# A change to a kernel

A Trainium2 kernel in Tile for eight cores. Each change is traced through the code before it is run; then its result is given, and at the end why.

## The inputs

From the reference program:

~~~python
kernel_name = 'mk_prb_d2_jaxref_r4_4eaf77'
~~~

The reference program's inputs, by name, type and shape, before any split over the cores:

~~~text
L0_attn_x: bfloat16 [8, 512, 256]
L0_attn_W_qkv: bfloat16 [256, 768]
L0_attn_b_qkv: bfloat16 [768]
L0_ffn_centroids: bfloat16 [8, 256]
L0_ffn_ln_g: bfloat16 [8, 256]
L0_ffn_ln_b: bfloat16 [8, 256]
L0_ffn_w1: bfloat16 [8, 1024, 256]
L0_ffn_b1: bfloat16 [8, 1024]
L0_ffn_w2: bfloat16 [8, 256, 1024]
L0_ffn_b2: bfloat16 [8, 256]
L1_attn_Wqkv_w: bfloat16 [768, 256]
L1_attn_Wqkv_b: bfloat16 [768]
L1_attn_conv_w: bfloat16 [256, 256, 3]
L1_attn_conv_b: bfloat16 [256]
L1_attn_out_w: bfloat16 [256, 256]
L1_attn_out_b: bfloat16 [256]
L1_ffn_U1: bfloat16 [256, 64]
L1_ffn_V1: bfloat16 [64, 1024]
L1_ffn_b1: bfloat16 [1024]
L1_ffn_U2: bfloat16 [1024, 64]
L1_ffn_V2: bfloat16 [64, 256]
L1_ffn_b2: bfloat16 [256]
~~~

## The kernel

This version passes the check below. Parts that the changes do not touch are left out, as marked.

~~~python
import struct
from concourse import mybir
import concourse.bass as bass
F32 = mybir.dt.float32
BF = mybir.dt.bfloat16
I32 = mybir.dt.int32
U32 = mybir.dt.uint32
F16 = mybir.dt.float16
AF = mybir.ActivationFunctionType
ALU = mybir.AluOpType
AX = mybir.AxisListType
NEG = -1e30
SHIFT0 = 30.0
CAP = 112
# ... lines 15 to 22 stand in the diff
def fill(eng, ap, bits):
    return eng.memset(ap.bitcast(F32), struct.unpack("<f", struct.pack("<HH", bits, bits))[0])
B_ONE, B_M30 = 0x3F80, 0xC1F0
def bcast(ap, n):
    return ap.unsqueeze(2).to_broadcast([ap.shape[0], ap.shape[1], n])
class Plan:
    def __init__(self, pools):
        self.free = dict(P=0.0, V=0.0, A=0.0, G=0.0)
        self.slots = {k: [0.0] * n for k, n in pools.items()}
        self.count = {k: 0 for k in pools}
        self.done = {}
        self.items = []
    def add(self, name, fn, deps=(), after=(), pe=0.0, post=(), pool=None, prio=0, lat=0.0):
        self.items.append((name, fn, tuple(deps), tuple(after), pe, tuple(post), pool, prio, lat))
    def start(self, it):
        name, fn, deps, after, pe, post, pool, prio, lat = it
        t = 0.0
# ... lines 40 to 47 stand in the diff
        while self.items:
            best = []
            for i, it in enumerate(self.items):
                if all(d in self.done for d in it[2]) and all(d in self.done for d in it[3]):
                    best.append((self.start(it), -it[7], i))
            lo = min(b[0] for b in best)
            t, _, i = min((b for b in best if b[0] <= lo + 0.2), key=lambda b: (b[1], b[2]))
            name, fn, deps, after, pe, post, pool, prio, lat = self.items.pop(i)
            fn()
            if pe:
                t += pe + 0.03
                self.free["P"] = t
            for e, d in post:
# ... lines 61 to 68 stand in the diff
    PE, V, A, G = nc.tensor, nc.vector, nc.scalar, nc.gpsimd
    out = outs[0]
    lp = nc.allow_low_precision("bf16 tiles")
    lp.__enter__()
    order = tc.manual_schedule(engines={mybir.EngineType.PE, mybir.EngineType.DVE, mybir.EngineType.Activation, mybir.EngineType.Pool})
    order.__enter__()
    def nosync(later, earlier):
        tc.add_manual_dep(
            later.ins, earlier.ins.name,
            mybir.DependencyInfo(mybir.DependencyClass.NoSync, mybir.DependencyReason.DATA),
            reason="order")
# ... lines 80 to 88 stand in the diff
        nc.sync.dma_start(out=x[:, 0:2, :], in_=xin[:, 0:2, :])
        nc.scalar.dma_start(out=x[:, 2:4, :], in_=xin[:, 2:4, :])
        cen = cp.tile([8, 256], BF, name="cen")
        nc.sync.dma_start(out=cen[:], in_=ins["L0_ffn_centroids"][:, :])
        w0 = cp.tile([128, 2, 768], BF, name="w0")
        nc.scalar.dma_start(out=w0[:], in_=ins["L0_attn_W_qkv"].rearrange("(k p) n -> p k n", p=128))
# ... lines 95 to 101 stand in the diff
                in_=src.rearrange("(g h d) -> g h d", g=n, h=4))
# ... lines 103 to 113 stand in the diff
        nc.sync.dma_start(out=rows[R_LB:R_LB + 2, :], in_=ins["L0_ffn_ln_b"][bass.ds(pid, 1), :].rearrange("e (k p) -> (e k) p", p=128))
        nc.sync.dma_start(out=rows[R_B1:R_B1 + 8, :], in_=ins["L0_ffn_b1"][bass.ds(pid, 1), :].rearrange("e (k p) -> (e k) p", p=128))
        def row_bc(name, src):
            t = cp.tile([128, 256], BF, name=name)
# ... lines 118 to 120 left out
        w1n = cp.tile([128, 8, 256], BF, name="w1n")
        nc.sync.dma_start(out=w1n[:], in_=ins["L0_ffn_w1"][bass.ds(pid, 1), :, :].rearrange("e (t p) d -> p (e t) d", p=128))
        w2n = cp.tile([128, 2, 1024], BF, name="w2n")
        nc.sync.dma_start(out=w2n[:], in_=ins["L0_ffn_w2"][bass.ds(pid, 1), :, :].rearrange("e (t p) f -> p (e t) f", p=128))
        b2e = row_bc("b2e", ins["L0_ffn_b2"][bass.ds(pid, 1), :].rearrange("e d -> (e d)"))
# ... lines 126 to 132 left out
        v1 = cp.tile([64, 1024], BF, name="v1")
# ... lines 134 to 149 left out
        ident = cp.tile([128, 128], BF, name="ident")
        G.affine_select(out=ident[:], in_=ones[:], pattern=[[1, 128]], compare_op=ALU.is_equal, fill=0.0, base=0, channel_multiplier=-1)
# ... lines 152 to 158 left out
        G.affine_select(out=earlier[:], in_=ones[:], pattern=[[1, 128]], compare_op=ALU.is_gt, fill=0.0, base=0, channel_multiplier=-1)
        slots = cp.tile([128, 8 * CAP], F16, name="slots")
        G.iota(slots[:], pattern=[[1, 8 * CAP]], base=0, channel_multiplier=0, allow_small_or_imprecise_dtypes=True)
        xT = wk.tile([128, 2, 512], BF, name="xT")
        vec = cp.tile([128, NR], F32, name="vec")
# ... lines 164 to 167 left out
        for hb in range(2):
            tp = ps_m.tile([128, 2, 256], BF, tag="m", name="tpr")
            for i in range(2):
                for k in range(2):
# ... lines 172 to 178 stand in the diff
            for t in (2 * hb, 2 * hb + 1):
                V.bn_stats(out=st[:, t, :], in_=x[:, t, :])
# ... lines 181 to 183 left out
        V.tensor_scalar(out=ve[:], in0=mv[:, :, 1], scalar1=EPS, scalar2=None, op0=ALU.add)
        ve2 = wk.tile([128, 4], F32, name="ve2")
        V.tensor_scalar(out=ve2[:], in0=mv[:, :, 1], scalar1=1.0 + EPS, scalar2=EPS * EPS, op0=ALU.mult, op1=ALU.add)
        rstd = wk.tile([128, 4], F32, name="rstd")
        G.tensor_tensor(out=rstd[:], in0=ve[:], in1=mhalf[:], op=ALU.pow)
        s2 = wk.tile([128, 4], F32, name="s2")
# ... lines 190 to 196 stand in the diff
            for k in range(2):
                PE.matmul(pr[:, t, :], lhsT=xT[:, k, t * 128:(t + 1) * 128], rhs=cT[:, k, :], start=(k == 0), stop=(k == 1))
        csum = wk.tile([128, 8], F32, name="csum")
        V.tensor_copy(csum[:], pcs[:])
        aff = wk.tile([128, 4, 8], F32, name="aff")
        muc = wk.tile([128, 4, 8], F32, name="muc")
        V.tensor_tensor(out=muc[:], in0=bcast(mv[:, :, 0], 8), in1=csum[:].unsqueeze(1).to_broadcast([128, 4, 8]), op=ALU.mult)
        V.tensor_tensor(out=aff[:], in0=pr[:], in1=muc[:], op=ALU.subtract)
        mx = wk.tile([128, 4], F32, name="mx")
        V.tensor_reduce(out=mx[:], in_=aff[:], axis=AX.X, op=ALU.max)
        eq = wk.tile([128, 4, 8], F32, name="eq")
        V.tensor_tensor(out=eq[:], in0=aff[:], in1=bcast(mx[:], 8), op=ALU.is_equal)
        xn = wk.tile([128, 4, 256], BF, name="xn")
        nmr = wk.tile([128, 4], F32, name="nmr")
        V.scalar_tensor_tensor(out=nmr[:], in0=mv[:, :, 0], scalar=-1.0, in1=rstd[:], op0=ALU.mult, op1=ALU.mult)
        for t in range(2):
            A.activation(out=xn[:, t, :], in_=x[:, t, :], func=AF.Identity, bias=nmr[:, t:t + 1], scale=rstd[:, t:t + 1])
        V.tensor_tensor(out=eq[:], in0=eq[:], in1=desc[:], op=ALU.mult)
        cm = wk.tile([128, 4], F32, name="cm")
        V.tensor_reduce(out=cm[:], in_=eq[:], axis=AX.X, op=ALU.max)
        oh = wk.tile([128, 4, 8], BF, name="oh")
        V.tensor_tensor(out=oh[:], in0=desc[:], in1=bcast(cm[:], 8), op=ALU.is_equal)
# ... lines 219 to 221 left out
        tp = ps_m.tile([128, 2, 512], BF, tag="m", name="tpx")
# ... lines 223 to 235 left out
        V.tensor_scalar(out=hn[:, 0, :], in0=x[:, 0, :], scalar1=mv[:, 0, 0:1], scalar2=s2[:, 0:1], op0=ALU.subtract, op1=ALU.mult)
        pos = wk.tile([128, 4, 8], F32, name="pos")
        V.tensor_tensor(out=pos[:], in0=pc[:], in1=oh[:], op=ALU.mult)
        ixs = wk.tile([128, 4], F32, name="ixs")
        V.tensor_reduce(out=ixs[:], in_=pos[:], axis=AX.X, op=ALU.add)
        S = wk.tile([128, 4, 8, CAP], BF, tag="b1", name="S")
# ... lines 242 to 249 left out
        kT = wk.tile([128, 4, 512], BF, name="kT0")
        def proj0(g, ek=V, eq_=A):
# ... lines 252 to 263 left out
        def projv(t):
            p = ps_m.tile([128, 256], F32, tag="m", name="pv")
            for k in range(2):
                PE.matmul(p[:], lhsT=xnT[:, k, t * 128:(t + 1) * 128], rhs=w0[:, k, 512:768], start=(k == 0), stop=(k == 1))
            V.tensor_tensor(out=v32[:, t, :, 0:16], in0=p[:].rearrange("p (h d) -> p h d", d=16), in1=bv0[:].rearrange("p (h d) -> p h d", d=16), op=ALU.add)
# ... lines 269 to 281 left out
        with tc.collective(replica_groups=ALL8, shared_outs=[recv[:]], sems=1) as cc:
            inc = cc.remote_dma_broadcast_einops(
                recv.rearrange("p r k c -> p r (k c)"), disp.rearrange("p s k c -> p s (k c)"),
                remote_sem=cc.sems[0], rearrange="R P S F -> S P R F")
            cc.wait_inc(cc.sems[0], inc, acquire=[recv[:]])
        zl = wk.tile([128, 4], F32, name="zl")
        V.tensor_tensor(out=zl[:], in0=mx[:], in1=rstd[:], op=ALU.mult)
        alpha = wk.tile([128, 4], F32, name="alpha")
        A.activation(out=alpha[:], in_=zl[:], func=AF.Tanh, bias=0.0, scale=0.5)
        V.tensor_scalar(out=alpha[:], in0=alpha[:], scalar1=0.5, scalar2=0.5, op0=ALU.mult, op1=ALU.add)
        ixm = wk.tile([128, 4], F32, name="ixm")
        V.tensor_scalar(out=ixm[:], in0=ixs[:], scalar1=float(8 * CAP - 1), scalar2=None, op0=ALU.min)
# ... lines 294 to 296 left out
        w1T = wk.tile([128, 2, 1024], BF, name="w1T")
# ... lines 298 to 332 stand in the diff
        G.memset(hot[:, 0, 4:32], 1.0)
        spread = cp.tile([128, 2, 4, 2, 16], BF, name="spread")
        idq = ident.rearrange("p (c s) -> p c s", s=32)
# ... lines 336 to 338 left out
        ctx1 = wk.tile([128, 2, 514], BF, name="ctx1")
        G.memset(ctx1[:, :, 0:1], 0.0)
        G.memset(ctx1[:, :, 513:514], 0.0)
        obs = cp.tile([128, 256], F32, name="obs")
        G.tensor_tensor(out=obs[:], in0=ob[:], in1=fb2[:], op=ALU.add)
# ... lines 344 to 346 left out
        rh = wk.tile([128, 2, 8, CAP], BF, name="rh")
        hT = wk.tile([128, 8, 8, CAP], BF, tag="b2", name="hT")
# ... lines 349 to 364 stand in the diff
                o0[g] = ps_o.tile([128, 512], F32, tag="o", name="o0")
            for hh in range(4):
                PE.matmul(o0[g][32 * hh:32 * hh + 32, :], lhsT=v32[:, kt, 4 * g + hh, :], rhs=Ps0[g, kt, hh % 2][:, hh // 2, :],
                          start=(kt == 0), stop=(kt == 3), skip_group_check=True)
        def norm0(g):
            T = pp.tile([128, 16, 32], F32, tag="T0", bufs=2, name="T0")
            V.transpose(out=T[:], in_=o0[g][:].rearrange("p (j m) -> p m j", m=16))
            V.reciprocal(out=rd0[:, g, :], in_=T[:, :, 16])
            V.tensor_tensor(out=at[:, g, :].rearrange("p (m d) -> p m d", d=16), in0=T[:, :, 0:16], in1=bcast(rd0[:, g, :], 16), op=ALU.mult)
            G.tensor_tensor(out=rx[:, g, :], in0=rx[:, g, :], in1=at[:, g, :], op=ALU.add)
        def proj0_one(g, isq):
            p = ps_m.tile([128, 512], F32, tag="m", name="pqk")
            dst, off, bias = (qT, 0, R_Q0) if isq else (kT, 512, R_K0)
            for k in range(2):
# ... lines 379 to 395 stand in the diff
                         after=[("v0", g, kt - 1)] if kt else ([("v0", g - 1, 3)] if g else []), pe=640 * COL, prio=4)
            plan.add(("n0", g), lambda g=g: norm0(g), deps=[("v0", g, 3)], post=[("V", 1.3), ("G", 0.5)], prio=5)
        def ew1(k):
            tp = ps_m.tile([128, 8, 128], BF, tag="m", name="tw1")
            for f in range(8):
                PE.transpose(tp[:, f, :], w1n[:, f, k * 128:(k + 1) * 128], ident[:])
            V.tensor_copy(w1T[:, k, :], tp[:].rearrange("p f c -> p (f c)"))
        def ew2(h):
            tp = ps_m.tile([128, 4, 2, 128], BF, tag="m", name="tw2")
            for f in range(4):
                for k in range(2):
                    PE.transpose(tp[:, f, k, :], w2n[:, k, (4 * h + f) * 128:(4 * h + f + 1) * 128], ident[:])
            V.tensor_copy(w2T[:, 4 * h:4 * h + 4, :], tp[:].rearrange("p f k c -> p f (k c)"))
# ... lines 409 to 411 left out
        def ffn1(ch, f):
            p = ps_m.tile([128, 4, CAP], F32, tag="m", name="pf1")
            for k in range(2):
                PE.matmul(p[:], lhsT=w1T[:, k, f * 128:(f + 1) * 128], rhs=rh[:, k, ch * 4:ch * 4 + 4, :], start=(k == 0), stop=(k == 1))
            V.tensor_scalar(out=hT[:, f, ch * 4:ch * 4 + 4, :], in0=p[:], scalar1=vec[:, R_B1 + f:R_B1 + f + 1], scalar2=0.0, op0=ALU.add, op1=ALU.max)
        def ffn2(r):
            p = ps_m.tile([CAP, 256], F32, tag="m", name="pf2")
            for f in range(8):
                PE.matmul(p[:], lhsT=hT[:, f, r, :], rhs=w2T[:, f, :], start=(f == 0), stop=(f == 7))
            V.tensor_tensor(out=ysend[:, r, :], in0=p[:], in1=b2e[0:CAP, :], op=ALU.add)
        def send_back():
            yret3 = yret[:, :].rearrange("(r p) d -> p r d", p=CAP)
            with tc.collective(replica_groups=ALL8, shared_outs=[yret3], sems=1) as cc:
                inc = cc.remote_dma_broadcast_einops(
                    yret3, ysend[:], remote_sem=cc.sems[0], rearrange="R P S F -> S P R F")
                cc.wait_inc(cc.sems[0], inc, acquire=[yret3])
# ... lines 428 to 461 stand in the diff
                for i in range(2):
# ... lines 463 to 472 stand in the diff
        rs1 = wk.tile([128, 4], F32, name="rs1")
        xn1 = wk.tile([128, 4, 256], BF, name="xn1")
        xn1T = wk.tile([128, 2, 512], BF, name="xn1T")
        def l1_stats(t):
            V.scalar_tensor_tensor(out=x1[:, t, :], in0=yg[t][:], scalar=alpha[:, t:t + 1], in1=rx[:, t, :], op0=ALU.mult, op1=ALU.add)
            V.bn_stats(out=st1[:, t, :], in_=x1[:, t, :])
            V.bn_aggr(out=mv1[:, t, :], in_=st1[:, t, :])
        def l1_rstd(hb):
            a, b = 2 * hb, 2 * hb + 2
            V.tensor_scalar(out=ve1[:, a:b], in0=mv1[:, a:b, 1], scalar1=EPS, scalar2=None, op0=ALU.add)
            G.tensor_tensor(out=rs1[:, a:b], in0=ve1[:, a:b], in1=mhalf[:, a:b], op=ALU.pow)
        def l1_norm(t):
            V.tensor_scalar(out=xn1[:, t, :], in0=x1[:, t, :], scalar1=mv1[:, t, 0:1], scalar2=rs1[:, t:t + 1], op0=ALU.subtract, op1=ALU.mult)
        def l1_bias(t):
            G.tensor_tensor(out=x1[:, t, :], in0=x1[:, t, :], in1=obs[:], op=ALU.add)
        def l1_trans(hb):
            tp = ps_m.tile([128, 2, 256], BF, tag="m", name="tp1")
            for i in range(2):
# ... lines 491 to 516 stand in the diff
                                in1=bv1[:].rearrange("p (c b d) -> p c b d", b=2, d=16)[:, :, b, :], op=ALU.add)
        for t in range(4):
            plan.add(("x1", t), lambda t=t: l1_stats(t), deps=[("yg", t), ("n0", t)], post=[("V", 1.0)], prio=9)
        for hb in range(2):
            ts = (2 * hb, 2 * hb + 1)
            plan.add(("rs", hb), lambda hb=hb: l1_rstd(hb), deps=[("x1", t) for t in ts], post=[("V", 0.1), ("G", 0.6)], prio=9)
# ... lines 523 to 578 stand in the diff
                    acc[qb] = (ps_o.tile([128, 2, 256], F32, tag="o", name="num"), ps_o.tile([128, 256], F32, tag="o", name="den"))
                num, den = acc[qb]
                P = Ps[qb, g, pi, blk]
                for kt, c0, q0, n in segments(qb, blk):
                    fin = kt == (1 if qb == 0 else 3)
                    for dn in range(2):
                        for i, hh in enumerate(PAIRS[pi]):
                            h = 4 * g + hh
                            c, o, b = (h % 8) // 2, h // 8, h % 2
                            if dn == 0:
                                PE.matmul(num[32 * c:32 * c + 32, o, q0:q0 + n], lhsT=v4[:, kt, h // 2, b, :], rhs=P[:, i, c0:c0 + n],
# ... lines 590 to 595 left out
            def Fa(qb):
                num, den = acc[qb]
                denS = pp.tile([128, 256], F32, tag="denS", bufs=1, name="denS")
                A.copy(denS[:], den[:])
                numS = pp.tile([128, 2, 256], F32, tag="numS", bufs=2, name="numS")
                A.copy(numS[:], num[:])
                fin_[qb] = denS, numS
            def Fb(qb):
                rdn = pp.tile([128, 256], BF, tag="rdn", bufs=2, name="rdn")
                V.reciprocal(out=rdn[:], in_=fin_[qb][0][:])
                fin_[qb] += (rdn,)
            def Fc(qb):
                denS, numS, rdn = fin_[qb]
                lo = col0 + 256 * qb
                rb = ps_m.tile([128, 2, 256], F32, tag="m", name="rb")
                for o in range(2):
                    PE.matmul(rb[:, o, :], lhsT=spread[:, o].rearrange("p c b d -> p (c b d)"), rhs=rdn[:], start=True, stop=True)
# ... lines 613 to 630 stand in the diff
                    for pi in range(2):
# ... lines 632 to 661 stand in the diff
        def lr1():
            p = ps_m.tile([64, 512], F32, tag="m", name="pp1")
            for k in range(2):
                PE.matmul(p[:], lhsT=u1[:, k, :], rhs=xn1T[:, k, :], start=(k == 0), stop=(k == 1))
            V.tensor_copy(p1[:], p[:])
        def lr2(f):
            p = ps_m.tile([128, 512], F32, tag="m", name="ph1")
            PE.matmul(p[:], lhsT=v1[:, f * 128:(f + 1) * 128], rhs=p1[:], start=True, stop=True)
            A.activation(out=gl[:, f, :], in_=p[:], func=AF.Gelu_apprx_tanh, bias=vec[:, R_F1 + f:R_F1 + f + 1], scale=1.0)
        def lr3():
            p = ps_m.tile([64, 512], F32, tag="m", name="pq2")
# ... lines 673 to 682 stand in the diff
        attention(1, q2T, 1, ctx2, 0, lambda qb, j: [("conv", j)], [("lr2", 7)])
        xo = [wk.tile([128, 2, 256], BF, name=f"xo{qb}") for qb in range(2)]
        def outp(t):
            p = ps_m.tile([128, 256], F32, tag="m", name="po")
            for k in range(2):
                PE.matmul(p[:], lhsT=ctx2[:, k, t * 128:(t + 1) * 128], rhs=owt[:, k, :], start=(k == 0), stop=False)
            PE.matmul(p[:], lhsT=q2r[:, t * 128:(t + 1) * 128], rhs=v2[:], start=False, stop=True)
            V.tensor_tensor(out=xo[t // 2][:, t % 2, :], in0=p[:], in1=x1[:, t, :], op=ALU.add)
        def finish(qb):
            ev = every[qb]
            with tc.collective(replica_groups=ALL8, shared_outs=[ev[:]], sems=1) as cc:
                inc = cc.remote_dma_broadcast_einops(ev[:], xo[qb].rearrange("p a d -> p (a d)"), remote_sem=cc.sems[0], repeat="R p f -> S p R f")
                cc.wait_inc(cc.sems[0], inc, acquire=[ev[:]])
            ev4 = ev.rearrange("p r (t d) -> p r t d", d=256)
# ... lines 697 to 703 stand in the diff
    order.__exit__(None, None, None)
    lp.__exit__(None, None, None)
~~~

## The check

Each version is built for the chip and then run in the instruction-level simulator with its race detector on. The run must end, and the outputs must be finite and agree with the reference within bounds. A version can fail by a data race, a semaphore race, a deadlock, NaN or inf, wrong values, a read of memory that it has not written, or a refusal by the build. The simulator fills memory that was never written with NaN and refuses most reads of bytes that still belong to an earlier tile. Tile gives a tile its slot at its first write; tiles of one tag take their slots in the order in which the code first writes them, while other ready work may be reordered; a deadlock over slots is found when the kernel is built.

## Change 1, to the kernel above

~~~diff
--- before.py
+++ after.py
@@ -15,8 +15,7 @@
 ALL8 = [list(range(8))]
 PAIRS = ((0, 2), (1, 3))
 EPS = 1e-5
-R_LG, R_LB, R_B1, R_F1, R_Q0, R_K0, R_CV, R_Q1, R_K1, NR = 0, 2, 4, 12, 28, 32, 36, 39, 42, 45
-HG = ((0, 96), (96, 96), (192, 64))
+R_LG, R_LB, R_B1, R_F1, R_Q0, R_K0, R_K1, R_Q1, R_CV, NR = 0, 2, 4, 12, 28, 32, 36, 40, 44, 48
 NEG_BIG = 1e30
 def input_shard_spec():
     return {"L0_attn_x": (("core_a", "core_b", "hbm"), None, None)}
@@ -40,8 +39,9 @@
         for d in deps:
             t = max(t, self.done[d] + 0.12)
         if pool is not None:
-            sl = self.slots[pool]
-            t = max(t, sl[self.count[pool] % len(sl)] + 0.12)
+            sl = self.slots["m"]
+            for i in range(pool):
+                t = max(t, sl[(self.count["m"] + i) % len(sl)] + 0.12)
         eng = "P" if pe or not post else post[0][0]
         return max(t, self.free[eng])
     def run(self):
@@ -61,8 +61,9 @@
                 t = max(t + (0.12 if pe or e != post[0][0] else 0.0), self.free[e]) + d
                 self.free[e] = t
             if pool is not None:
-                self.slots[pool][self.count[pool] % len(self.slots[pool])] = t
-                self.count[pool] += 1
+                for _ in range(pool):
+                    self.slots["m"][self.count["m"] % len(self.slots["m"])] = t
+                    self.count["m"] += 1
             self.done[name] = t + lat
 def kernel(tc, ins, outs):
     nc = tc.nc
@@ -80,9 +81,8 @@
     with tc.sbuf_pool(name="cst", bufs=1) as cp, \
          tc.sbuf_pool(name="wk", bufs=1) as wk, \
          tc.sbuf_pool(name="pp", bufs=4) as pp, \
-         tc.psum_pool(name="ps_s", bufs=2) as ps_s, \
          tc.psum_pool(name="ps_o", bufs=2) as ps_o, \
-         tc.psum_pool(name="ps_m", bufs=2) as ps_m, \
+         tc.psum_pool(name="ps_m", bufs=6) as ps_m, \
          tc.tile_pool(name="dr", bufs=1, space=bass.MemoryType.DRAM) as dr:
         x = cp.tile([128, 4, 256], BF, name="x")
         xin = ins["L0_attn_x"][0].rearrange("(t p) d -> p t d", p=128)
@@ -95,7 +95,7 @@
         rows = cp.tile([NR, 128], BF, name="rows")
         fill(V, rows[:], 0)
         V.memset(rows[0:32, 16::32], -SHIFT0)
-        V.memset(rows[R_K0:R_K0 + 4, 16::32], 1.0)
+        V.memset(rows[R_K0:R_K0 + 8, 16::32], 1.0)
         def head_rows(eng, r0, src, n):
             eng.dma_start(
                 out=rows[r0:r0 + n, :].rearrange("g (h e) -> g h e", h=4)[:, :, 0:16],
@@ -103,11 +103,9 @@
         b0 = ins["L0_attn_b_qkv"]
         b1 = ins["L1_attn_Wqkv_b"]
         head_rows(nc.sync, R_Q0, b0[0:512], 8)
-        for r0, off in ((R_Q1, 0), (R_K1, 256)):
-            nc.sync.dma_start(out=rows[r0:r0 + 3, 0:96], in_=b1[off:off + 288].rearrange("(j c) -> j c", c=96))
-        cvb = ins["L1_attn_conv_b"]
-        nc.sync.dma_start(out=rows[R_CV:R_CV + 2, 0:96], in_=cvb[0:192].rearrange("(j c) -> j c", c=96))
-        nc.sync.dma_start(out=rows[R_CV + 2:R_CV + 3, 0:64], in_=cvb[192:256].rearrange("(j c) -> j c", c=64))
+        head_rows(nc.sync, R_Q1, b1[0:256], 4)
+        head_rows(nc.sync, R_K1, b1[256:512], 4)
+        head_rows(nc.sync, R_CV, ins["L1_attn_conv_b"][0:256], 4)
         nc.sync.dma_start(out=rows[R_F1:R_F1 + 8, :], in_=ins["L1_ffn_b1"].rearrange("(k p) -> k p", p=128))
         pid = nc.sync.partition_id()
         nc.sync.dma_start(out=rows[R_LG:R_LG + 2, :], in_=ins["L0_ffn_ln_g"][bass.ds(pid, 1), :].rearrange("e (k p) -> (e k) p", p=128))
@@ -172,7 +170,7 @@
                     PE.transpose(tp[:, k, i * 128:(i + 1) * 128], x[:, 2 * hb + i, k * 128:(k + 1) * 128], ident[:])
             A.copy(xT[:, :, hb * 256:(hb + 1) * 256], tp[:])
             if hb == 0:
-                tpc = ps_s.tile([128, 2, 8], BF, tag="s", name="tpc")
+                tpc = ps_m.tile([128, 2, 8], BF, tag="m", name="tpc")
                 for k in range(2):
                     PE.transpose(tpc[:, k, :], cen[:, k * 128:(k + 1) * 128], ident[0:8, 0:8])
                 A.copy(cT[:], tpc[:])
@@ -190,7 +188,7 @@
         glast_const = G.tensor_tensor(out=s2[:], in0=ve2[:], in1=mhalf[:], op=ALU.pow)
         for k in range(2):
             G.tensor_copy(wp0[:, k, :, 0:16], w0[:, k, 0:512].rearrange("p (h d) -> p h d", d=16))
-        pcs = ps_s.tile([128, 8], F32, tag="s", name="pcs")
+        pcs = ps_m.tile([128, 8], F32, tag="m", name="pcs")
         for k in range(2):
             PE.matmul(pcs[:], lhsT=ones[:], rhs=cT[:, k, :], start=(k == 0), stop=(k == 1))
         for t in range(4):
@@ -298,35 +296,26 @@
         w2T = wk.tile([128, 8, 256], BF, name="w2T")
         rx = wk.tile([128, 4, 256], F32, name="rx")
         G.tensor_tensor(out=rx[:], in0=x[:], in1=xn[:], op=ALU.add)
-        hmask = cp.tile([128, 6], F32, name="hmask")
-        hm2 = cp.tile([128, 6], F32, name="hm2")
-        G.memset(hmask[:], 1.0)
-        G.affine_select(out=hmask[:], in_=hmask[:], pattern=[[-16, 6]], compare_op=ALU.is_ge, fill=0.0, base=0, channel_multiplier=1)
-        G.affine_select(out=hmask[:], in_=hmask[:], pattern=[[16, 6]], compare_op=ALU.is_ge, fill=0.0, base=15, channel_multiplier=-1)
-        G.memset(hm2[:], 1.0)
-        G.affine_select(out=hm2[:], in_=hm2[:], pattern=[[-1, 6]], compare_op=ALU.is_equal, fill=0.0, base=-96, channel_multiplier=1)
-        G.tensor_tensor(out=hmask[:], in0=hmask[:], in1=hm2[:], op=ALU.add)
-        q1T = wk.tile([128, 3, 512], BF, name="q1T")
-        k1T = wk.tile([128, 3, 512], BF, name="k1T")
-        q2T = wk.tile([128, 3, 512], BF, name="q2T")
-        kz1 = wk.tile([128, 16, 512], BF, name="kz1")
-        fill(G, q1T[64:128], 0)
-        fill(G, k1T[64:128], B_ONE)
-        fill(G, q2T[64:128], 0)
+        q1T = wk.tile([128, 4, 512], BF, name="q1T")
+        k1T = wk.tile([128, 4, 512], BF, name="k1T")
+        q2T = wk.tile([128, 4, 512], BF, name="q2T")
+        wp1 = cp.tile([128, 2, 32, 32], BF, name="wp1")
+        wp1f = wp1.rearrange("p k h e -> p k (h e)")
+        fill(G, wp1[:, :, :, 16:32], 0)
+        cwp = cp.tile([128, 3, 2, 16, 32], BF, name="cwp")
+        cwpf = cwp.rearrange("p a k h e -> p a k (h e)")
+        fill(G, cwp[:, :, :, :, 16:32], 0)
         v4 = cp.tile([128, 4, 8, 2, 32], BF, name="v4")
         fill(G, v4[:], 0)
-        negT = cp.tile([128, 128], BF, name="negT")
-        fill(G, negT[:], 0)
-        G.affine_select(out=negT[:], in_=negT[:], pattern=[[1, 128]], compare_op=ALU.is_ge, fill=NEG, base=0, channel_multiplier=-1)
         negN = cp.tile([128, 512], BF, name="negN")
         fill(G, negN[:], 0)
         G.affine_select(out=negN[:, 384:512], in_=negN[:, 384:512], pattern=[[-1, 128]], compare_op=ALU.is_ge, fill=NEG, base=0, channel_multiplier=1)
         nident = cp.tile([128, 128], BF, name="nident")
         G.tensor_scalar(out=nident[:], in0=ident[:], scalar1=-1.0, scalar2=None, op0=ALU.mult)
         junk = [cp.tile([128, 512], BF, name=f"junk{i}") for i in range(4)]
-        mpad = cp.tile([128, 2, 2, 3, 32], F32, name="mpad")
-        mpb = cp.tile([128, 2, 2, 3, 32], BF, name="mpb")
-        G.memset(mpad[:], 0.0)
+        mpad = cp.tile([128, 2, 2, 4, 4], F32, name="mpad")
+        mpb = cp.tile([128, 2, 2, 4, 128], BF, name="mpb")
+        fill(G, mpb[:], 0)
         hot = cp.tile([128, 4, 32], BF, name="hot")
         G.memset(hot[:], 1.0)
         G.affine_select(out=hot[:], in_=hot[:], pattern=[[1, 4], [-1, 32]], compare_op=ALU.is_equal, fill=0.0, base=0, channel_multiplier=0)
@@ -349,16 +338,17 @@
         ysend = wk.tile([CAP, 8, 256], BF, name="ysend")
         yret = nc.dram_tensor("yret", [8 * CAP, 256], BF, kind="Internal")
         yg = [wk.tile([128, 256], BF, name=f"yg{t}") for t in range(4)]
-        plan = Plan({"s": 2, "m": 2})
-        COL = 0.512e-3
+        plan = Plan({"m": 6})
+        COL = 0.6e-3
         Ps0, o0 = {}, {}
         def score0(g, kt, pi):
-            s = ps_s.tile([128, 2, 512], F32, tag="s", name="s0")
+            ss = [ps_m.tile([128, 512], F32, tag="m", name="s0") for _ in range(2)]
             for i, hh in enumerate(PAIRS[pi]):
-                PE.matmul(s[:, i, :], lhsT=kT[32 * hh:32 * hh + 32, g, kt * 128:(kt + 1) * 128],
+                PE.matmul(ss[i][:], lhsT=kT[32 * hh:32 * hh + 32, g, kt * 128:(kt + 1) * 128],
                           rhs=qT[32 * hh:32 * hh + 32, g, :], start=True, stop=True)
-            P = pp.tile([128, 2, 512], BF, tag="P", bufs=6, name="P0")
-            A.activation(out=P[:], in_=s[:], func=AF.Exp, bias=0.0, scale=1.0)
+            P = pp.tile([128, 2, 512], BF, tag="P", bufs=8, name="P0")
+            for i in range(2):
+                A.activation(out=P[:, i, :], in_=ss[i][:], func=AF.Exp, bias=0.0, scale=1.0)
             Ps0[g, kt, pi] = P
         def value0(g, kt):
             if kt == 0:
@@ -379,17 +369,17 @@
                 PE.matmul(p[:], lhsT=wp0f[:, k, off + g * 128: off + (g + 1) * 128], rhs=xnT[:, k, :], start=(k == 0), stop=(k == 1))
             V.tensor_scalar(out=dst[:, g, :], in0=p[:], scalar1=vec[:, bias + g:bias + g + 1], scalar2=None, op0=ALU.add)
         for t in range(4):
-            plan.add(("projv", t), lambda t=t: projv(t), pe=512 * COL, post=[("V", 0.45)], pool="m", prio=9)
+            plan.add(("projv", t), lambda t=t: projv(t), pe=512 * COL, post=[("V", 0.45)], pool=1, prio=9)
         for g in (2, 3):
             for q in (0, 1):
-                plan.add(("proj0", g, q), lambda g=g, q=q: proj0_one(g, q), pe=1024 * COL, post=[("V", 0.6)], pool="m", prio=2)
+                plan.add(("proj0", g, q), lambda g=g, q=q: proj0_one(g, q), pe=1024 * COL, post=[("V", 0.6)], pool=1, prio=2)
         prev = None
         for g in range(4):
             for kt in range(4):
                 for pi in range(2):
                     plan.add(("s0", g, kt, pi), lambda g=g, kt=kt, pi=pi: score0(g, kt, pi),
                              deps=[("proj0", g, q) for q in (0, 1)] if g >= 2 else [], after=[prev] if prev else [],
-                             pe=600 * COL, post=[("A", 1.27)], pool="s", prio=3)
+                             pe=600 * COL, post=[("A", 0.95)], pool=2, prio=3)
                     prev = ("s0", g, kt, pi)
                 plan.add(("v0", g, kt), lambda g=g, kt=kt: value0(g, kt),
                          deps=[("s0", g, kt, 0), ("s0", g, kt, 1), ("projv", kt)] + ([("n0", g - 2)] if g >= 2 else []),
@@ -428,34 +418,34 @@
         def gather(t):
             G.indirect_dma_start(out=yg[t][:], out_offset=None, in_=yret[:, :], in_offset=bass.IndirectOffsetOnAxis(ap=ixi[t][:], axis=0))
         for k in range(2):
-            plan.add(("ew1", k), lambda k=k: ew1(k), pe=0.65, post=[("V", 0.7)], pool="m", prio=6)
+            plan.add(("ew1", k), lambda k=k: ew1(k), pe=0.65, post=[("V", 0.7)], pool=1, prio=6)
         for h in range(2):
-            plan.add(("ew2", h), lambda h=h: ew2(h), pe=0.65, post=[("V", 0.7)], pool="m", prio=1)
+            plan.add(("ew2", h), lambda h=h: ew2(h), pe=0.65, post=[("V", 0.7)], pool=1, prio=1)
         plan.add("recv", lambda: None, lat=5.0, prio=10)
         plan.add("rh", scale_recv, deps=["recv"], post=[("V", 1.2)], prio=7)
         for ch in range(2):
             for f in range(8):
-                plan.add(("f1", ch, f), lambda ch=ch, f=f: ffn1(ch, f), deps=["rh", ("ew1", 0), ("ew1", 1)], pe=896 * COL, post=[("V", 0.55)], pool="m", prio=7)
+                plan.add(("f1", ch, f), lambda ch=ch, f=f: ffn1(ch, f), deps=["rh", ("ew1", 0), ("ew1", 1)], pe=896 * COL, post=[("V", 0.55)], pool=1, prio=7)
             for r in range(4 * ch, 4 * ch + 4):
-                plan.add(("f2", r), lambda r=r: ffn2(r), deps=[("f1", ch, f) for f in range(8)] + [("ew2", 0), ("ew2", 1)], pe=2048 * COL, post=[("V", 0.35)], pool="m", prio=7)
+                plan.add(("f2", r), lambda r=r: ffn2(r), deps=[("f1", ch, f) for f in range(8)] + [("ew2", 0), ("ew2", 1)], pe=2048 * COL, post=[("V", 0.35)], pool=1, prio=7)
         plan.add("ret", send_back, deps=[("f2", r) for r in range(8)], post=[("G", 3.0)], prio=8)
         for t in range(4):
             plan.add(("yg", t), lambda t=t: gather(t), deps=["ret"], after=[("yg", t - 1)] if t else [], post=[("G", 1.0)], lat=2.2, prio=8)
-        wt1 = wk.tile([128, 2, 768], BF, name="wt1")
-        cwt = wk.tile([128, 3, 2, 256], BF, name="cwt")
+        wt1 = wk.tile([128, 2, 256], BF, name="wt1")
         owt = wk.tile([128, 2, 256], BF, name="owt")
         cw3 = cwn.rearrange("p t (i k) -> p t i k", k=3)
         def tq1(k):
             tp = ps_m.tile([128, 6, 128], BF, tag="m", name="tq1")
             for i in range(6):
                 PE.transpose(tp[:, i, :], wq1[:, i, k * 128:(k + 1) * 128], ident[:])
-            V.tensor_copy(wt1[:, k, :], tp[:].rearrange("p i c -> p (i c)"))
+            V.tensor_copy(wp1[:, k, :, 0:16], tp[:, 0:4, :].rearrange("p i (h d) -> p (i h) d", d=16))
+            V.tensor_copy(wt1[:, k, :], tp[:, 4:6, :].rearrange("p i c -> p (i c)"))
         def tcw(tap):
             tp = ps_m.tile([128, 2, 2, 128], BF, tag="m", name="tcw")
             for k in range(2):
                 for i in range(2):
                     PE.transpose(tp[:, k, i, :], cw3[:, i, k * 128:(k + 1) * 128, tap], ident[:])
-            V.tensor_copy(cwt[:, tap], tp[:].rearrange("p k i c -> p k (i c)"))
+            V.tensor_copy(cwp[:, tap, :, :, 0:16], tp[:].rearrange("p k i (h d) -> p k (i h) d", d=16))
         def tow():
             tp = ps_m.tile([128, 2, 2, 128], BF, tag="m", name="tow")
             for k in range(2):
@@ -463,10 +453,10 @@
                     PE.transpose(tp[:, k, i, :], own[:, i, k * 128:(k + 1) * 128], ident[:])
             V.tensor_copy(owt[:], tp[:].rearrange("p k i c -> p k (i c)"))
         for k in range(2):
-            plan.add(("tq1", k), lambda k=k: tq1(k), pe=0.5, post=[("V", 0.5)], pool="m", prio=1)
+            plan.add(("tq1", k), lambda k=k: tq1(k), pe=0.5, post=[("V", 0.5)], pool=1, prio=1)
         for tap in range(3):
-            plan.add(("tcw", tap), lambda tap=tap: tcw(tap), pe=0.35, post=[("V", 0.35)], pool="m")
-        plan.add("tow", tow, pe=0.35, post=[("V", 0.35)], pool="m")
+            plan.add(("tcw", tap), lambda tap=tap: tcw(tap), pe=0.35, post=[("V", 0.35)], pool=1)
+        plan.add("tow", tow, pe=0.35, post=[("V", 0.35)], pool=1)
         st1 = wk.tile([128, 4, 6], F32, name="st1")
         mv1 = wk.tile([128, 4, 2], F32, name="mv1")
         ve1 = wk.tile([128, 4], F32, name="ve1")
@@ -491,26 +481,18 @@
                 for k in range(2):
                     PE.transpose(tp[:, k, i * 128:(i + 1) * 128], xn1[:, 2 * hb + i, k * 128:(k + 1) * 128], ident[:])
             A.copy(xn1T[:, :, hb * 256:(hb + 1) * 256], tp[:])
-        def l1_qk(hb, j):
-            c, n = HG[j]
+        def l1_qk(hb, g):
             hs = slice(hb * 256, (hb + 1) * 256)
             p = ps_m.tile([128, 2, 256], F32, tag="m", name="pqk1")
-            for i, off in ((0, 256), (1, 0)):
+            for i, off in ((0, 512), (1, 0)):
                 for k in range(2):
-                    PE.matmul(p[0:n, i, :], lhsT=wt1[:, k, off + c:off + c + n], rhs=xn1T[:, k, hs], start=(k == 0), stop=(k == 1))
-            V.tensor_scalar(out=k1T[0:n, j, hs], in0=p[0:n, 0, :], scalar1=vec[0:n, R_K1 + j:R_K1 + j + 1], scalar2=None, op0=ALU.add)
-            A.activation(out=q1T[0:n, j, hs], in_=p[0:n, 1, :], func=AF.Identity, bias=vec[0:n, R_Q1 + j:R_Q1 + j + 1], scale=1.0)
-        def l1_keyz(hb, h, eng):
-            j, i = h // 6, h % 6
-            hs = slice(hb * 256, (hb + 1) * 256)
-            if eng == "A":
-                A.activation(out=kz1[:, h, hs], in_=k1T[:, j, hs], func=AF.Copy, bias=0.0, scale=hmask[:, i:i + 1])
-            else:
-                (V if eng == "V" else G).tensor_scalar(out=kz1[:, h, hs], in0=k1T[:, j, hs], scalar1=hmask[:, i:i + 1], scalar2=None, op0=ALU.mult)
+                    PE.matmul(p[:, i, :], lhsT=wp1f[:, k, off + g * 128:off + (g + 1) * 128], rhs=xn1T[:, k, hs], start=(k == 0), stop=(k == 1))
+            V.tensor_scalar(out=k1T[:, g, hs], in0=p[:, 0, :], scalar1=vec[:, R_K1 + g:R_K1 + g + 1], scalar2=None, op0=ALU.add)
+            A.activation(out=q1T[:, g, hs], in_=p[:, 1, :], func=AF.Identity, bias=vec[:, R_Q1 + g:R_Q1 + g + 1], scale=1.0)
         def l1_v(t):
             p = ps_m.tile([128, 256], F32, tag="m", name="pv1")
             for k in range(2):
-                PE.matmul(p[:], lhsT=xn1T[:, k, t * 128:(t + 1) * 128], rhs=wt1[:, k, 512:768], start=(k == 0), stop=(k == 1))
+                PE.matmul(p[:], lhsT=xn1T[:, k, t * 128:(t + 1) * 128], rhs=wt1[:, k, :], start=(k == 0), stop=(k == 1))
             for b in range(2):
                 V.tensor_tensor(out=v4[:, t, :, b, b * 16:b * 16 + 16],
                                 in0=p[:].rearrange("p (c b d) -> p c b d", b=2, d=16)[:, :, b, :],
@@ -523,56 +505,55 @@
             for t in ts:
                 plan.add(("xn1", t), lambda t=t: l1_norm(t), deps=[("rs", hb)], post=[("V", 0.32)], prio=9)
                 plan.add(("x1b", t), lambda t=t: l1_bias(t), deps=[("xn1", t)], post=[("G", 0.5)], prio=-1)
-            plan.add(("xT1", hb), lambda hb=hb: l1_trans(hb), deps=[("xn1", t) for t in ts], pe=0.3, post=[("A", 0.4)], pool="m", prio=9)
-            for j in range(3):
-                plan.add(("qk1", hb, j), lambda hb=hb, j=j: l1_qk(hb, j), deps=[("xT1", hb), ("tq1", 0), ("tq1", 1)], pe=1024 * COL, post=[("V", 0.39), ("A", 0.4)], pool="m", prio=9 - j)
-                for i in range(HG[j][1] // 16):
-                    e, d = (("V", 0.2), ("A", 0.45), ("V", 0.2))[i % 3]
-                    plan.add(("kz", hb, 6 * j + i), lambda hb=hb, j=j, i=i, e=e: l1_keyz(hb, 6 * j + i, e), deps=[("qk1", hb, j)], post=[(e, d)], prio=8 - j)
+            plan.add(("xT1", hb), lambda hb=hb: l1_trans(hb), deps=[("xn1", t) for t in ts], pe=0.3, post=[("A", 0.4)], pool=1, prio=9)
+            for g in range(4):
+                plan.add(("qk1", hb, g), lambda hb=hb, g=g: l1_qk(hb, g), deps=[("xT1", hb), ("tq1", 0), ("tq1", 1)], pe=1024 * COL, post=[("V", 0.39), ("A", 0.4)], pool=1, prio=9 - g)
             for t in ts:
-                plan.add(("v1", t), lambda t=t: l1_v(t), deps=[("xT1", hb), ("tq1", 0), ("tq1", 1)], pe=512 * COL, post=[("V", 0.8)], pool="m", prio=4)
+                plan.add(("v1", t), lambda t=t: l1_v(t), deps=[("xT1", hb), ("tq1", 0), ("tq1", 1)], pe=512 * COL, post=[("V", 0.8)], pool=1, prio=4)
         nR = [0]
         def attention(a, qsrc, which, ctxT, col0, qdeps, sdeps):
             acc, Ps = {}, {}
-            def R(h, ts):
-                j, i = h // 6, h % 6
-                sn = ps_m.tile([128, 512], F32, tag="m", name="sn")
-                c = 0
+            def R(g, pi, ts):
                 segs = []
                 for t in ts:
-                    segs.append((t, c, 128 * (t + 1)))
-                    c += 128 * (t + 1)
+                    segs.append((t, 128 * t, 128 * (t + 1)) if len(ts) > 1 else (t, 0, 128 * (t + 1)))
+                sn = [ps_m.tile([128, 512], F32, tag="m", name="sn") for _ in range(2)]
                 for t, c0, n in segs:
-                    PE.matmul(sn[:, c0:c0 + n], lhsT=qsrc[:, j, t * 128:(t + 1) * 128], rhs=kz1[:, h, 0:n], start=True, stop=True, skip_group_check=True)
-                for t, c0, n in segs:
-                    V.tensor_tensor_reduce(out=junk[nR[0] % 4][:, 0:n], in0=sn[:, c0:c0 + n], in1=negN[:, 512 - n:512], scale=1.0, scalar=-3e38,
-                                           op0=ALU.add, op1=ALU.max, accum_out=mpad[:, which, t % 2, j, i:i + 1])
-                    nR[0] += 1
-            def M(j):
-                V.tensor_copy(mpb[:, which, :, j, :], mpad[:, which, :, j, :])
-            def Q(qb, j):
+                    for i, hh in enumerate(PAIRS[pi]):
+                        PE.matmul(sn[i][:, c0:c0 + n], lhsT=qsrc[32 * hh:32 * hh + 32, g, t * 128:(t + 1) * 128],
+                                  rhs=k1T[32 * hh:32 * hh + 32, g, 0:n], start=True, stop=True, skip_group_check=True)
+                for i, hh in enumerate(PAIRS[pi]):
+                    for t, c0, n in segs:
+                        V.tensor_tensor_reduce(out=junk[nR[0] % 4][:, 0:n], in0=sn[i][:, c0:c0 + n], in1=negN[:, 512 - n:512], scale=1.0, scalar=-3e38,
+                                               op0=ALU.add, op1=ALU.max, accum_out=mpad[:, which, t % 2, g, hh:hh + 1])
+                        nR[0] += 1
+            def M(g):
+                V.tensor_copy(mpb[:, which, :, g, 16::32], mpad[:, which, :, g, :])
+            def Q(qb, g):
                 p = ps_m.tile([128, 256], F32, tag="m", name="pqa")
+                PE.matmul(p[:], lhsT=ident[:], rhs=qsrc[:, g, qb * 256:(qb + 1) * 256], start=True, stop=False, skip_group_check=True)
                 for qt in range(2):
-                    PE.matmul(p[96:128, qt * 128:(qt + 1) * 128], lhsT=mpb[:, which, qt, j, :], rhs=nident[:], start=True, stop=True)
-                A.copy(qsrc[96:128, j, qb * 256:(qb + 1) * 256], p[96:128, :])
+                    PE.matmul(p[:, qt * 128:(qt + 1) * 128], lhsT=mpb[:, which, qt, g, :], rhs=nident[:], start=False, stop=True, skip_group_check=True)
+                A.copy(qsrc[:, g, qb * 256:(qb + 1) * 256], p[:])
             def segments(qb, blk):
                 if qb == 0:
                     return [(0, 0, 0, 256), (1, 256, 128, 128)]
                 return [(0, 0, 0, 256), (1, 256, 0, 256)] if blk == 0 else [(2, 0, 0, 256), (3, 256, 128, 128)]
             def S(qb, g, pi, blk):
                 segs = segments(qb, blk)
-                diag = qb == 0 or blk == 1
                 w = segs[-1][1] + segs[-1][3]
-                s = ps_s.tile([128, 2, 512], F32, tag="s", name="s1")
-                for i, hh in enumerate(PAIRS[pi]):
-                    h = 4 * g + hh
-                    for kt, c0, q0, n in segs:
-                        PE.matmul(s[:, i, c0:c0 + n], lhsT=kz1[:, h, kt * 128:(kt + 1) * 128],
-                                  rhs=qsrc[:, h // 6, qb * 256 + q0:qb * 256 + q0 + n], start=True, stop=not diag, skip_group_check=True)
-                        if diag:
-                            PE.matmul(s[:, i, c0:c0 + 128], lhsT=ident[:], rhs=negT[:], start=False, stop=True, skip_group_check=True)
-                P = pp.tile([128, 2, 512], BF, tag="P", bufs=6, name="P1")
-                A.activation(out=P[:, :, 0:w], in_=s[:, :, 0:w], func=AF.Exp, bias=0.0, scale=0.25)
+                ss = [ps_m.tile([128, 512], F32, tag="m", name="s1") for _ in range(2)]
+                for kt, c0, q0, n in segs:
+                    for i, hh in enumerate(PAIRS[pi]):
+                        PE.matmul(ss[i][:, c0:c0 + n], lhsT=k1T[32 * hh:32 * hh + 32, g, kt * 128:(kt + 1) * 128],
+                                  rhs=qsrc[32 * hh:32 * hh + 32, g, qb * 256 + q0:qb * 256 + q0 + n], start=True, stop=True, skip_group_check=True)
+                P = pp.tile([128, 2, 512], BF, tag="P", bufs=8, name="P1")
+                for i in range(2):
+                    A.activation(out=P[:, i, 0:w], in_=ss[i][:, 0:w], func=AF.Exp, bias=0.0, scale=0.25)
+                if qb == 0 or blk == 1:
+                    d = P[:].rearrange("p i (b c) -> p i b c", b=2)[:, :, :, 0:128]
+                    for i in range(2):
+                        G.affine_select(out=d[:, i], in_=d[:, i], pattern=[[0, 2], [1, 128]], compare_op=ALU.is_ge, fill=0.0, base=0, channel_multiplier=-1)
                 Ps[qb, g, pi, blk] = P
             def N(qb, g, pi, blk):
                 if qb not in acc:
@@ -613,18 +594,18 @@
                 V.tensor_tensor(out=ctxT[:, :, lo:lo + 256], in0=numS[:], in1=rb[:], op=ALU.mult)
             lastR = []
             for qb in range(2):
-                for j in range(3):
+                for g in range(4):
                     rs = []
-                    for h in range(6 * j, min(6 * j + 6, 16)):
+                    for pi in range(2):
                         for ts in ([(0, 1)] if qb == 0 else [(2,), (3,)]):
                             n = sum(128 * (t + 1) for t in ts)
-                            plan.add((a, "R", h, ts), lambda h=h, ts=ts: R(h, ts), deps=[("kz", hb, h) for hb in range(qb + 1)] + qdeps(qb, j), after=lastR,
-                                     pe=n * COL + 0.03, post=[("V", n * 1.04e-3 + 0.08 * len(ts))], pool="m", prio=3)
-                            rs.append((a, "R", h, ts))
-                            lastR = [(a, "R", h, ts)]
-                    plan.add((a, "M", qb, j), lambda j=j: M(j), deps=rs, after=[(a, "Q", qb - 1, j)] if qb else [], post=[("V", 0.1)], prio=6)
-                    plan.add((a, "Q", qb, j), lambda qb=qb, j=j: Q(qb, j), deps=[(a, "M", qb, j)], pe=0.2, post=[("A", 0.3)], pool="m", prio=6)
-                    lastR = lastR + [(a, "M", qb, j)]
+                            plan.add((a, "R", g, pi, ts), lambda g=g, pi=pi, ts=ts: R(g, pi, ts), deps=qdeps(qb, g), after=lastR,
+                                     pe=n * COL + 0.05, post=[("V", 2 * (n * 1.04e-3 + 0.07 * len(ts)))], pool=2, prio=5)
+                            rs.append((a, "R", g, pi, ts))
+                            lastR = [(a, "R", g, pi, ts)]
+                    plan.add((a, "M", qb, g), lambda g=g: M(g), deps=rs, after=[(a, "Q", qb - 1, g)] if qb else [], post=[("V", 0.08)], prio=6)
+                    plan.add((a, "Q", qb, g), lambda qb=qb, g=g: Q(qb, g), deps=[(a, "M", qb, g)], pe=512 * COL, post=[("A", 0.3)], pool=1, prio=6)
+                    lastR = lastR + [(a, "M", qb, g)]
             lastS, lastN = list(sdeps), []
             for qb in range(2):
                 for g in range(4):
@@ -632,30 +613,31 @@
                         for blk in range(qb + 1):
                             u = (qb, g, pi, blk)
                             w = 384 if qb == 0 or blk == 1 else 512
-                            mk = 0 if qb == 1 and blk == 0 else 512
-                            plan.add((a, "S") + u, lambda u=u: S(*u), deps=[(a, "Q", qb, j) for j in {4 * g // 6, (4 * g + 3) // 6}], after=lastS,
-                                     pe=(2 * w + mk) * COL, post=[("A", 0.22 + 2 * w / 960)], pool="s", prio=4)
+                            post = [("A", 2 * (0.03 + w * 0.87e-3))]
+                            if qb == 0 or blk == 1:
+                                post.append(("G", 0.6))
+                            plan.add((a, "S") + u, lambda u=u: S(*u), deps=[(a, "Q", qb, g)], after=lastS,
+                                     pe=w * COL + 0.05, post=post, pool=2, prio=3)
                             lastS = [(a, "S") + u]
                             plan.add((a, "N") + u, lambda u=u: N(*u), deps=[(a, "S") + u, ("v1", 2 * qb), ("v1", 2 * qb + 1)] + ([(a, "Fa", qb - 1)] if qb else [("n0", 3), (0, "Fa", 1)] if a else [("n0", 3)]),
-                                     after=lastN, pe=w * COL + 0.1, prio=5)
+                                     after=lastN, pe=w * COL + 0.1, prio=4)
                             lastN = [(a, "N") + u]
-                plan.add((a, "Fa", qb), lambda qb=qb: Fa(qb), deps=lastN, post=[("A", 1.1)], prio=7)
-                plan.add((a, "Fb", qb), lambda qb=qb: Fb(qb), deps=[(a, "Fa", qb)], post=[("V", 1.67)], prio=2)
-                plan.add((a, "Fc", qb), lambda qb=qb: Fc(qb), deps=[(a, "Fb", qb)], pe=512 * COL, post=[("V", 0.6)], pool="m", prio=6)
+                plan.add((a, "Fa", qb), lambda qb=qb: Fa(qb), deps=lastN, post=[("A", 0.8)], prio=7)
+                plan.add((a, "Fb", qb), lambda qb=qb: Fb(qb), deps=[(a, "Fa", qb)], post=[("V", 1.67)], prio=4)
+                plan.add((a, "Fc", qb), lambda qb=qb: Fc(qb), deps=[(a, "Fb", qb)], pe=512 * COL, post=[("V", 0.6)], pool=1, prio=6)
             return lastS
         e1 = attention(0, q1T, 0, ctx1, 1, lambda qb, j: [("qk1", qb, j)], [])
-        def conv(j):
-            c, m = HG[j]
-            p = ps_s.tile([128, 2, 512], F32, tag="s", name="pcv")
+        def conv(g, lo, hi):
+            p = ps_m.tile([128, 512], F32, tag="m", name="pcv")
             n = 0
             for tap in range(3):
                 for k in range(2):
-                    PE.matmul(p[0:m, 0, :], lhsT=cwt[:, tap, k, c:c + m], rhs=ctx1[:, k, tap:tap + 512], start=(n == 0), stop=(n == 5))
+                    PE.matmul(p[:, lo:hi], lhsT=cwpf[:, tap, k, g * 128:(g + 1) * 128], rhs=ctx1[:, k, lo + tap:hi + tap], start=(n == 0), stop=(n == 5))
                     n += 1
-            V.tensor_scalar(out=q2T[0:m, j, :], in0=p[0:m, 0, :], scalar1=vec[0:m, R_CV + j:R_CV + j + 1], scalar2=None, op0=ALU.add)
-        for j in range(3):
-            plan.add(("conv", j), lambda j=j: conv(j), deps=[(0, "Fc", 0), (0, "Fc", 1), ("tcw", 0), ("tcw", 1), ("tcw", 2)], after=e1,
-                     pe=6 * 512 * COL, post=[("V", 0.6)], pool="s", prio=5)
+            V.tensor_scalar(out=q2T[:, g, lo:hi], in0=p[:, lo:hi], scalar1=vec[:, R_CV + g:R_CV + g + 1], scalar2=None, op0=ALU.add)
+        for g in range(4):
+            plan.add(("conv", g), lambda g=g: conv(g, 0, 512), deps=[(0, "Fc", 0), (0, "Fc", 1), ("tcw", 0), ("tcw", 1), ("tcw", 2)],
+                     pe=6 * 512 * COL, post=[("V", 0.6)], pool=1, prio=5)
         p1 = wk.tile([64, 512], BF, name="p1")
         gl = wk.tile([128, 8, 512], BF, tag="b1", name="gl")
         q2r = wk.tile([64, 512], BF, name="q2r")
@@ -673,10 +655,10 @@
             for f in range(8):
                 PE.matmul(p[:], lhsT=u2[:, f, :], rhs=gl[:, f, :], start=(f == 0), stop=(f == 7))
             V.tensor_copy(q2r[:], p[:])
-        plan.add("lr1", lr1, deps=[("xT1", 0), ("xT1", 1)], pe=1024 * COL, post=[("V", 0.55)], pool="m")
+        plan.add("lr1", lr1, deps=[("xT1", 0), ("xT1", 1)], pe=1024 * COL, post=[("V", 0.55)], pool=1)
         for f in range(8):
-            plan.add(("lr2", f), lambda f=f: lr2(f), deps=["lr1"], after=[(0, "Fa", 1)] + ([("lr2", f - 1)] if f else []), pe=512 * COL, post=[("A", 0.6)], pool="m", prio=4)
-        plan.add("lr3", lr3, deps=[("lr2", f) for f in range(8)], pe=4096 * COL, post=[("V", 0.55)], pool="m", prio=-1)
+            plan.add(("lr2", f), lambda f=f: lr2(f), deps=["lr1"], after=[(0, "Fa", 1)] + ([("lr2", f - 1)] if f else []), pe=512 * COL, post=[("A", 0.6)], pool=1, prio=4)
+        plan.add("lr3", lr3, deps=[("lr2", f) for f in range(8)], pe=4096 * COL, post=[("V", 0.55)], pool=1, prio=-1)
         ctx2 = wk.tile([128, 2, 512], BF, name="ctx2")
         every = [wk.tile([128, 8, 512], BF, tag=f"b{i + 2}", name=f"every{i}") for i in range(2)]
         outr = out.rearrange("r (t p) d -> p r t d", p=128)
@@ -697,7 +679,7 @@
             for i in range(2):
                 (nc.sync, nc.scalar)[i if qb else 0].dma_start(out=outr[:, :, 2 * qb + i, :], in_=ev4[:, :, i, :])
         for t in range(4):
-            plan.add(("po", t), lambda t=t: outp(t), deps=[(1, "Fc", t // 2), "lr3", "tow", ("x1b", t)], pe=768 * COL, post=[("V", 0.35)], pool="m", prio=3)
+            plan.add(("po", t), lambda t=t: outp(t), deps=[(1, "Fc", t // 2), "lr3", "tow", ("x1b", t)], pe=768 * COL, post=[("V", 0.35)], pool=1, prio=3)
         for qb in range(2):
             plan.add(("fin", qb), lambda qb=qb: finish(qb), deps=[("po", 2 * qb), ("po", 2 * qb + 1)], post=[("G", 3.0)], prio=3)
         plan.run()
~~~

### Trace

1. Hunks in diff order.
   - `R_*`: order K1 36, Q1 40, CV 44, with `NR` 48; `HG` goes.
   - `Plan`: one ring "m" of 6, and an item may take 1 or 2 slots.
   - Pools: `ps_s` goes, `ps_m` becomes 6 buffers. `tpc`, `pcs`, scores and conv move to tag "m".
   - `rows`: ones memset widened to 8 rows; layer-1 biases go through `head_rows`.
   - Constants: `hmask`, `kz1`, `negT` go. `wp1`, `cwp` arrive, `q1T/k1T/q2T` get 4 groups, and `mpad/mpb` change shape.
   - `score0`: two one-bank tiles; "P" gets 8 buffers.
   - `tq1`, `tcw`, `l1_qk`, R, M, Q, S, conv: 32-row padded heads, with the mask moved to GpSimd.
   - Plan entries: costs, priorities and deps change.

2. PSUM space. Tag "m" maxima: `[128,512]` F32 is 2048 B, `[128,8,128]` BF 2048 B, `[128,2,256]` F32 2048 B, and `pf1` 4*112*4 = 1792 B. So 6 banks, plus 2 for tag "o", is 8 of 8. No printed line still names `ps_s` after the change. The allocation of `pr` and `pc` is left out.

3. Bias rows. The fill zeroes all 48 rows. `rows[0:32,16::32]` is -30, and `rows[32:40,16::32]` is 1.0, starting at partition 32. `head_rows` writes only columns 0:16 of each 32, so K1 rows 36..39 keep 1.0 at 16, 48, 80, 112. Q1 rows 40..43 and CV rows 44..47 keep 0 there. `b1[0:256]` with g=4, h=4 gives d=16. The transpose to `vec` is left out, but `vec` is `[128, NR]`.

4. Weights. `wq1` has six 128-blocks: 0..1 q, 2..3 k, 4..5 v. `tp[:, 0:4, :]` as `p (i h) d` gives 32 heads of 16 (step 128 = 8*16, so the merge holds) into `wp1[:, k, :, 0:16]`. In `wp1f`, q is columns 0..511 and k 512..1023; `((0, 512), (1, 0))` puts k in `p[:,0]`, which feeds `k1T`. `wt1` keeps v as 256 columns, which `l1_v` uses whole. Is the padding written? `fill(G, wp1[:, :, :, 16:32], 0)` and the `cwp` fill do it; the inner run of 16 BF is 8 F32 words starting at a 4-byte boundary. The `cwp` fill's outer 3, 2, 16 have steps 1024, 512, 32, one regular run of 96, so the pattern is small.

5. Are all rows of `q1T/k1T/q2T` written, now that the fills are gone? `l1_qk` writes `[:, g, hs]` on 128 partitions for g 0..3, and conv writes `q2T[:, g, 0:512]`. Rows 17..31 of each head are 0; row 16 is 0 in q and 1 in k.

6. R. For ts=(0,1) the segments are (0,0,128) and (1,128,256), columns 0..383; for (3,), 0..511. The `start=True` of the second segment clears bits, not the first segment's data, and nothing accumulates. Can two row tiles share a bank? Pair (0,2) uses `sn[0]` and `sn[1]`, separate tiles, and each bank sees a single row tile. The Trainium skill's PSUM page makes different row tiles in one bank a collision; here each has its own.

7. R's deps dropped the loop over `hb`. For qb=1, `k1T[..., 0:n]` with n 384 or 512 needs both halves, but `qdeps(1,g)` names only `("qk1",1,g)`. Is `("qk1",0,g)` traced earlier? The chain `after=lastR` puts every qb=1 R after all qb=0 R's, each of which waits for its own `("qk1",0,g)`. So the writes come first. For a=1, conv depends on `(0,"Fc",*)`, later still.

8. M and Q. `accum_out` fills `mpad[:, which, t%2, g, hh:hh+1]` for hh 0,2 and then 1,3, both t, so all 8 cells are written before M although the memset went. `mpb[..., 16::32]` has 4 columns per 128, matching `[128,2,4]`. M(1,g) overwrites after `(a,"Q",0,g)`. Q's first matmul copies q with `start=True` over 256 columns and sets the bits; the two `start=False` ones add `-mpb` at rows 16+32hh on columns 0:128 and 128:256. By the skill's accumulate rule they add. The copy back touches only columns of its own qb, and R for that qb has run before M.

9. S. For qb=0, keys 0 land in columns 0..255 and keys 1 in 256..383; for qb=1, blk 1 likewise with kt 2, 3. The `b=2` view's 0:128 gives columns 0..127 and 256..383, exactly the diagonals, both below w=384, so nothing unwritten is read. Value `c - p >= 0` keeps query ≥ key. Future scores may exceed the maximum before the mask; `fill=0.0` replaces rather than multiplies, and overflow would need a raw gap above about 350, implausible for normalized inputs. GpSimd works on SBUF only.

10. Conv. `cwpf` columns g*128 cover heads 4g..4g+3. `ctx1` is 514 wide, and `tap:512+tap` ends at 514. The dropped `after=e1` was an ordering aid; the data deps on both Fc and all taps remain.

11. Slot deadlock. Each "m" tile is written and read inside one function, so six slots turn over in traced order. "P" is held from S to N or from s0 to v0. Can more than 8 be open? A ninth activation would wait for a value matmul behind later score matmuls. In the planner a score item needs two of six ring slots, so about three outrun the Activation engine; N (4) outranks S (3), and v0 (4) outranks s0 (3). For qb=1, N waits for Fa, one 0.8 item; v0 with g=2 waits for n0(0), a whole group earlier. FFN matmul items loading Vector can delay n0, but they hold the same ring and delay the scores too. The exact order cannot be counted by hand, so some risk stays.

12. SBUF. `kz1` frees 16384 B, while `cwt`, the smaller `wt1` and `negT` free about 5.4 KB. Added: `cwp` 6144, `wp1` 4096, `mpb` about 3.7 KB net, P 4096, q/k 3072. Net is slightly negative.

13. Planner names. M, Q and R use g 0..3, `("conv", j)` exists for 0..3, and no `"kz"` dep remains in printed lines. `slots["m"]` is the only ring.

14. Weighing. No certain fault appears. The riskiest new access is R's read of `k1T` across both halves, closed by `after=lastR`; the remaining doubt is how far scores outrun the "P" slots. The forecast is that the version passes.

Verdict before the run: it passes the check (chance of passing: 80 in 100).

### Result

The version produced NaN or inf.

~~~text
concourse.bass_interp.WorkerFailure: Worker process crashed during simulation: 1 (exit code 1), 2 (exit code 1), 3 (exit code 1), 4 (exit code 1), 5 (exit code 1), 6 (exit code 1), 7 (exit code 1), 8 (exit code 1)
Worker 1 raised bass_rust.NonfiniteError: dt.float32@s1_1170_set:[[512, 128], [1, 384]]_acted has 2 nonfinite elements, 0.004069010416666666%
(The other workers' errors are in this exception's `raised`, and on stderr.)
~~~

## Trying a fix

The message names an `s1` tile, an activation result and `[1, 384]`: the `Exp` in `S` with `w` = 384, a diagonal block. Two of 128*384 = 49152 elements are nonfinite, which is the printed 0.00407 percent; so few point to overflow. `Q` subtracts a maximum that `R` took over keys up to the query. A later key may score higher, and at `scale=0.25` fp32 `Exp` overflows above a raw gap of about 355. The change removed the `negT` matmuls that ran before `Exp`; its `G.affine_select` comes after it. Step 9 weighed that gap and called it implausible. A repair must bound the future scores before `Exp`. Clamping both diagonal squares in PSUM on Vector does so and keeps the new mask.

~~~diff
--- before.py
+++ after.py
@@ -548,4 +548,8 @@
                         PE.matmul(ss[i][:, c0:c0 + n], lhsT=k1T[32 * hh:32 * hh + 32, g, kt * 128:(kt + 1) * 128],
                                   rhs=qsrc[32 * hh:32 * hh + 32, g, qb * 256 + q0:qb * 256 + q0 + n], start=True, stop=True, skip_group_check=True)
+                if qb == 0 or blk == 1:
+                    for i in range(2):
+                        sd = ss[i][:].rearrange("p (b c) -> p b c", b=2)[:, :, 0:128]
+                        V.tensor_scalar(out=sd, in0=sd, scalar1=120.0, scalar2=None, op0=ALU.min)
                 P = pp.tile([128, 2, 512], BF, tag="P", bufs=8, name="P1")
                 for i in range(2):
~~~

Diagonal scores reach `Exp` at 120 or less, so its result stays at or below exp(30), finite, and the select then writes 0 over future keys. Allowed scores lie near or below 0, so the clamp leaves them alone. Columns 0..127 and 256..383 are all written. No tile is added and the plan's costs stand, so slot order is unchanged. The remaining risk is a second fault in later code that the crash hid. Chance of passing: 86 in 100.

The patched version passed the check.

The run confirms that bounding the diagonal scores before `AF.Exp` removes the nonfinite results; the patched version was not run on a chip. The patch cures the fault: the select now meets finite values. It gives up the direct step from score matmul to exponential in diagonal blocks, putting two Vector passes in PSUM between them, which `post` leaves out of the plan's costs. No other printed exponential has a mask after it.

## Why change 1 failed

What decides the case is the set of keys behind the subtracted maximum. `R` adds `negN` before `op1=ALU.max`, so row 16 of each head in `qsrc` carries a bound for allowed keys only; query 0 has just key 0 in it. An allowed score can exceed the bound by no more than rounding, while a future score has none. Before the change, `negT` in PSUM held those scores far below zero when `AF.Exp` read them.

On a chip only the checker objects: the faulty elements are future keys, and `fill=0.0` replaces them before `N` reads `P` (not run).

The trace in hindsight. Step 9 reached the place and closed it wrongly: "overflow would need a raw gap above about 350, implausible for normalized inputs". The threshold was right. That the gap stays below it was assumed from normalization, which by itself does not keep the distance between a future score and a causal maximum under that threshold.

The printed `in1=negN[:, 512 - n:512]` settles that the subtracted maximum sets no such bound. The step also named `fill=0.0`, which rightly replaces the values in `P`, but the fill comes after the activation has produced its result and cannot keep that result finite. Step 14 then left the exponential out and kept the "P" slots as its remaining doubt; the patched version passed with the order of the plan and the slots unchanged.

Step 12 miscounts: `mpb` grows by 3328 B and `mpad` shrinks by 1280 B, so 2048 B net for the two, not 3.7 KB. The conclusion, a net decrease, stands.

To carry over. When a causal mask moves from before an exponential to after it, check whether the subtracted maximum covers the masked keys; if it covers only allowed keys, a masked score can overflow in the exponential and be reported before the mask removes it.
